# A change to a kernel

A Trainium2 kernel in raw Bass. Each change is traced through the code before it is run; then its result is given, and at the end why.

## The inputs

From the reference program:

~~~python
kernel_name = 'mk_cond_seq_d2_seqx_r4_13ce27'
~~~

The reference program's inputs, by name, type and shape:

~~~text
x: float32 [16, 256, 256]
cond_1024: float32 [16, 256]
mask_BxSxSx11_ik0: int32 [16, 256, 256, 11]
L0_cond_W_self: float32 [256, 512]
L0_cond_b_self: float32 [256]
L0_cond_w_bias: float32 [11]
L0_cond_b_bias: float32 []
L0_cond_Wq: float32 [2, 256, 256]
L0_cond_bq: float32 [2, 256]
L0_cond_Wk: float32 [2, 256, 256]
L0_cond_bk: float32 [2, 256]
L0_cond_Wout: float32 [2, 16, 16, 256]
L0_cond_bout: float32 [2, 256]
L1_cond_mat_qkv_w: float32 [768, 256]
L1_cond_q_bias: float32 [256]
L1_cond_v_bias: float32 [256]
L1_cond_scale_mul: float32 [1, 16, 1, 1]
L1_cond_proj_w: float32 [256, 256]
L1_cond_proj_b: float32 [256]
L1_cond_ada_w: float32 [1536, 256]
L1_cond_ada_b: float32 [1536]
L1_cond_fc1_w: float32 [1024, 256]
L1_cond_fc1_b: float32 [1024]
L1_cond_fc2_w: float32 [256, 1024]
L1_cond_fc2_b: float32 [256]
~~~

## The kernel

This version passes the check below. Parts that the changes do not touch are left out, as marked.

~~~python
from contextlib import ExitStack
import concourse.bass as bass
from concourse import mybir
from concourse.alu_op_type import AluOpType as ALU
F32 = mybir.dt.float32
BF16 = mybir.dt.bfloat16
F32R = mybir.dt.float32r
I32 = mybir.dt.int32
ACT = mybir.ActivationFunctionType
AX_X = mybir.AxisListType.X
P = 128
B, N, F = 16, 256, 256
T = N // P
C2 = F // P
H, HD = 16, 16
HT = P // HD
M, L = 20, 11
G4 = 4 * M
DFF = 1024
# ... lines 20 to 24 left out
SLOT = 16
NSLOT = 6
KROWS = NSLOT * SLOT
HH = T * 2 * H
# ... lines 29 to 31 left out
def ge(eng, sem, value):
    if not isinstance(value, int) or value > 0:
        eng.wait_ge(sem, value)
def turns(turn, eng, stages, first=0, last=B):
    def peeled(i):
        turn(*(i - back if 0 <= i - back < B else None for back in range(stages)), i % 2)
    for i in range(first, 5):
        peeled(i)
    with eng.Fori(0, (B - 6) // 2) as i:
        turn(*(i * 2 + 5 - back for back in range(stages)), 1)
        turn(*(i * 2 + 6 - back for back in range(stages)), 0)
    for i in range(B - 1, last):
        peeled(i)
# ... lines 45 to 48 left out
def build(nc, t):
    with ExitStack() as top:
        def alloc(scope, name, shape, dt=F32):
            return scope.enter_context(nc.sbuf_tensor(name, shape, dt))
        def sems(scope, *names):
            return [scope.enter_context(nc.semaphore(n)) for n in names]
        ps = top.enter_context(nc.psum_tensor("ps", [P, 8, 512], F32))
        x_res = alloc(top, "x_res", [P, B * T, F])
        ident = alloc(top, "ident", [P, P])
        ident_b = alloc(top, "ident_b", [P, P], BF16)
        ones = alloc(top, "ones", [P, P])
        neg_half = alloc(top, "neg_half", [P, 2 * T])
        ln_eps = alloc(top, "ln_eps", [P, 2 * T])
        zero = alloc(top, "zero", [P, 1])
# ... lines 63 to 70 stand in the diff
        b_proj = alloc(top, "b_proj", [P, C2])
        b_fc1 = alloc(top, "b_fc1", [P, DFF // P])
        b_fc2 = alloc(top, "b_fc2", [P, C2])
        head_scale = alloc(top, "head_scale", [P, H])
# ... lines 75 to 99 stand in the diff
            w_x = alloc(graph, "w_x", [P, C2, F])
            w_q = alloc(graph, "w_q", [P, 2, C2, F])
# ... lines 102 to 265 left out
            g = dict(
                x_res=x_res, ident=ident, ones=ones, head_of_row=head_of_row, w_x=w_x, w_q=w_q, b_self=b_self, b_q=b_q,
                b_out_sum=b_out_sum, w_label=w_label, b_label=b_label, q_cond=q_cond, k_all=k_all, v_all=v_all, xT=xT, adj=adj, ada=ada,
                w_ada=w_ada, b_ada=b_ada, silu=silu, ada_in=ada_in, xT_in=xT_in, adj_in=adj_in, ident_b=ident_b, ones_b=ones_b,
                neg_half=neg_half, ln_eps=ln_eps, w_qkv=w_qkv, w_proj=w_proj, bias_qk=bias_qk, b_v=b_v, b_proj=b_proj,
                head_scale=head_scale, late_weights=late_weights, LATE=LATE, place_offset=place_offset, stats=stats,
# ... lines 272 to 282 stand in the diff
    x_in = alloc(scope, "x_in", [P, 2, T, F])
    weighted = alloc(scope, "weighted", [P, E2 * L])
# ... lines 285 to 301 left out
def norm_stats(nc, x_res, b, stats, stats_made):
    for tt in range(T):
        nc.vector.bn_stats(stats[:, tt, :], x_res[:, bass.ds(b * T + tt, 1), :].rearrange("p a f -> p (a f)")).then_inc(stats_made, 1)
def norm_moments(nc, stats, mean_var, mv_made):
    for tt in range(T):
        nc.vector.bn_aggr(mean_var[:, tt, :], stats[:, tt, :]).then_inc(mv_made, 1)
def norm_root(pool, nc, b, mean_var, g, var_eps, rstd, mv_made, eps_made, rstd_made):
    pool.wait_ge(mv_made, T * (b + 1))
# ... lines 310 to 316 stand in the diff
    xT, adj, xT_in, adj_in = g["xT"], g["adj"], g["xT_in"], g["adj_in"]
    ada, w_ada, b_ada, silu, ada_in = g["ada"], g["w_ada"], g["b_ada"], g["silu"], g["ada_in"]
    (x_in, weighted, count, no_edge, label_bias, edge_bias, nz, cond, qT, k_blocks, v_masked, v_blocks, scores, row_max, total, inverse, weightT, mixT) = graph_buffers
    ident_b, ones_b = g["ident_b"], g["ones_b"]
    w_qkv, w_proj, bias_qk = g["w_qkv"], g["w_proj"], g["bias_qk"]
    b_v, b_proj, head_scale = g["b_v"], g["b_proj"], g["head_scale"]
    place_offset, row_head, rest, parts = g["place_offset"], g["row_head"], g["rest"], g["parts"]
    stats, mean_var, var_eps, rstd, x_hat, x1T = g["stats"], g["mean_var"], g["var_eps"], g["rstd"], g["x_hat"], g["x1T"]
    qk, squares, sum_sq, minus_half, root = g["qk"], g["squares"], g["sum_sq"], g["minus_half"], g["root"]
    root_sq, root_err, three_halves = g["root_sq"], g["root_err"], g["three_halves"]
    qkn = squares
    x_arrived = sems(scope, "x_in_arrived_even", "x_in_arrived_odd")
    (sums_mm, nz_made, cond_made, feat_mm, feat_out, q_mm, q_out, kb_made, vm_made, vt_mm,
     vb_made, cnt_made, lab_w, lab_made, neg_made, edge_made, aff_mm, aff_out, edge_max, shifted, weight_exp,
     sum_made, rec_made, norm_made, wT_mm, wT_out, mix_mm, mixT_made, out_mm, x_made, ada_mm, ada_out) = sems(
        scope, "sums_mm", "nz_made_g", "cond_made", "feat_mm", "feat_out", "q_mm", "q_out",
        "kb_made", "vm_made", "vt_mm", "vb_made", "cnt_made", "lab_w", "lab_made", "neg_made", "edge_made",
        "aff_mm", "aff_out", "edge_max", "shifted", "weight_exp", "sum_made", "rec_made", "norm_made", "wT_mm", "wT_out",
# ... lines 335 to 354 stand in the diff
     res_mm, res_made, ones_set, key_ones_in, gated_bias, seeded, pairs_made, blocks_made) = sems(
        scope, "stats_made", "mv_made", "eps_made", "rstd_made", "xhat_made", "xt_mm", "x1_out", "qk_mm", "qk_out", "v_mm",
        "v_out", "sq_made", "ss_made", "root_step", "qkn_made", "qkt_mm", "high_made", "rest_made", "mid_made", "low_made",
        "parts_out", "stack_in", "s_mm", "max_made_a", "m_mm", "m_out", "m_low_in", "m_high_in", "st_mm", "exp_made_a",
        "pv_mm_a", "os_out", "otok_mm", "den_made", "otok_made", "ot_mm", "ot_out", "proj_mm", "proj_out", "res_mm",
# ... lines 360 to 365 stand in the diff
    SLOTS = 10
    GROUPS = 8
    GROUPS_AT = ((), (0,), (1,), (2,), (3,), (4,), (5,), (6,), (7,), ())
    VALUES = (3, 4, 6, 9)
    QK_BANK, PV_BANK, SIDE, COLS = 2, 0, 5, 6
# ... lines 371 to 377 left out
    def _(sp):
# ... lines 379 to 421 left out
        sp.dma_start(x_in[:, 1], t["x"][(B - 1) * N:B * N, :].rearrange("(t p) f -> p t f", p=P)).then_inc(x_arrived[1], 16)
        put_part(0, 0, 0, high_made)
        put_part(0, 0, 1, mid_made)
# ... lines 425 to 431 stand in the diff
        def shift(b, par, d):
            pool.wait_ge(edge_max, 2 * b + d + 1)
            nc.gpsimd.tensor_tensor(scores[:, par, d], scores[:, par, d], row_max[:, d].unsqueeze(3).broadcast_to([P, T, H, M]),
                                    ALU.subtract).then_inc(shifted, 1)
        def normalise(b, par, d):
            pool.wait_ge(rec_made, 2 * b + d + 1)
            nc.gpsimd.tensor_tensor(scores[:, par, d], scores[:, par, d], inverse[:, d].unsqueeze(3).broadcast_to([P, T, H, M]),
                                    ALU.mult).then_inc(norm_made, 1)
# ... lines 440 to 481 left out
        def blocks_of_pairs(f, par):
# ... lines 483 to 493 left out
            for k in range(C2):
                nc.gpsimd.tensor_tensor(key_blocks[:, par, k], key_sums[:, k * KP:(k + 1) * KP].unsqueeze(1).broadcast_to([P, HT, KP]),
                                        row_head[:].unsqueeze(2).broadcast_to([P, HT, KP]), ALU.mult).then_inc(blocks_made, 1)
        def turn(f, b, c, d, par):
# ... lines 498 to 500 left out
            if f is not None:
                roots(f)
# ... lines 503 to 508 stand in the diff
        normalise(B - 1, 1, 0)
        normalise(B - 1, 1, 1)
        roots(0)
        pool.wait_ge(x_made, B)
        nc.gpsimd.memset(v_ones[:, :, :, :, HD:2 * HD], 1.0).then_inc(ones_set, 1)
# ... lines 514 to 520 stand in the diff
            act.wait_ge(shifted, 2 * b + d + 1)
# ... lines 522 to 557 left out
        def shift_scale(n, par, bank=SIDE):
            act.wait_ge(xt_mm, n + 1)
            ge(act, v_mm, n - 1)
            for k in range(C2):
                nc.scalar.activation(x1T[:, par, k, :], halves(ps, bank)[:, k, :], ACT.Identity,
                                     bias=ada[:, 4 * C2 + k, bass.ds(n, 1)],
                                     scale=ada[:, 2 * C2 + k, bass.ds(n, 1)]).then_inc(x1_out, 1)
# ... lines 565 to 589 left out
        def add_bias_v(d):
            act.wait_ge(ot_mm, d + 1)
            ge(act, proj_mm, d)
            for k in range(C2):
                nc.scalar.activation(oT[:, k, :], halves(ps, SIDE)[:, k, :], ACT.Identity, bias=b_v[:, k:k + 1]).then_inc(ot_out, 1)
        def gate(d):
            act.wait_ge(proj_mm, d + 1)
            ge(act, res_mm, d)
            if isinstance(d, int):
                ge(act, gated_bias, C2)
            for k in range(C2):
                nc.scalar.activation(projT[:, k, :], halves(ps, SIDE)[:, k, :], ACT.Identity, bias=b_gated[:, k, bass.ds(d, 1)],
                                     scale=ada[:, k, bass.ds(d, 1)]).then_inc(proj_out, 1)
# ... lines 603 to 612 left out
        def turn(f, b, c, d, par):
            for s in range(SLOTS):
# ... lines 615 to 618 left out
                if following(f) is not None and s == 4:
# ... lines 620 to 625 stand in the diff
                    add_bias_v(d)
# ... lines 627 to 632 left out
                if f is not None and s == 6:
                    high(f, par)
                if f is not None and s == 7:
# ... lines 636 to 641 stand in the diff
        exponentials(B - 1, 1, 0)
# ... lines 643 to 648 left out
        shift_scale(1, 1)
# ... lines 650 to 656 stand in the diff
            dve.wait_ge(x_made, n + 1)
            norm_stats(nc, x_res, n, stats, stats_made)
            dve.wait_ge(stats_made, T * (n + 1))
            norm_moments(nc, stats, mean_var, mv_made)
        def normalise(n):
            dve.wait_ge(rstd_made, n + 1)
            ge(dve, xt_mm, n)
            for tt in range(T):
                nc.vector.tensor_scalar(x_hat[:, tt, :], x_res[:, bass.ds(n * T + tt, 1), :].rearrange("p a f -> p (a f)"),
                                        mean_var[:, tt, 0:1], rstd[:, tt:tt + 1], ALU.subtract, ALU.mult).then_inc(xhat_made, 1)
# ... lines 667 to 777 left out
        def maxima(b, n):
# ... lines 779 to 781 left out
            dve.wait_ge(s_mm, GROUPS * b + n + 1)
# ... lines 783 to 785 left out
        def rests(f, par):
            for w in range(2):
# ... lines 788 to 796 stand in the diff
            for tt in range(T):
                nc.vector.tensor_tensor(o_tok[:, tt, :].rearrange("p (c h d) -> p h c d", c=C2, d=HD),
                                        places[:, tt, :, 0:HD].rearrange("p (h c) d -> p h c d", c=C2),
                                        denom[:, tt, :].rearrange("p (h c) -> p h c", c=C2).unsqueeze(3).broadcast_to([P, HT, C2, HD]),
                                        ALU.mult).then_inc(otok_made, 1)
        def residual(d):
            dve.wait_ge(res_mm, d + 1)
            x = x_res[:, bass.ds(d * T, T), :].rearrange("p t f -> p (t f)")
            nc.vector.tensor_tensor(x, ps[:, SIDE, :], x, ALU.add).then_inc(res_made, 1)
        def turn(f, b, c, d, par):
            ahead = following(f)
            for s in range(SLOTS):
# ... lines 809 to 828 left out
                if f is not None and s == 6:
# ... lines 830 to 835 stand in the diff
        take_qk(0, 0)
# ... lines 837 to 849 left out
        dve.wait_ge(g["late_weights"], g["LATE"])
# ... lines 851 to 857 stand in the diff
            pe.wait_ge(q_out, 4 * b + 2 * d + 2)
# ... lines 859 to 961 left out
        def norm_transposed(n, bank=SIDE):
            pe.wait_ge(xhat_made, T * (n + 1))
            ge(pe, v_out, n - 1)
            for tt in range(T):
                for k in range(C2):
                    mm = nc.tensor.transpose(halves(ps, bank)[:, k, tt * P:(tt + 1) * P], x_hat[:, tt, k * P:(k + 1) * P], ident[:])
            mm.then_inc(xt_mm, 1)
# ... lines 969 to 1027 left out
        def values(c, par, hg):
# ... lines 1029 to 1032 left out
            pe.wait_ge(exp_made, 8 * c + 2 * hg + 2)
            for kt in range(T):
                for j in range(4):
                    place = 4 * hg + j
                    mm = nc.tensor.matmul(halves(ps, PV_BANK)[32 * j:32 * j + 32, hg % 2, :],
                                          v_ones[:, par, kt, HT * (place % 2) + place // 2, :],
# ... lines 1039 to 1055 stand in the diff
            pe.wait_ge(v_out, min(d + 3, B) if isinstance(d, int) else d + 3)
# ... lines 1057 to 1064 left out
        def project(d):
            pe.wait_ge(ot_out, C2 * (d + 1))
            for m in range(C2):
                for k in range(C2):
                    mm = nc.tensor.matmul(halves(ps, SIDE)[:, m, :], w_proj[:, k, m * P:(m + 1) * P], oT[:, k, :],
                                          start=(k == 0), stop=(k == C2 - 1))
            mm.then_inc(proj_mm, 1)
        def residual(d):
            pe.wait_ge(proj_out, C2 * (d + 1))
            for tt in range(T):
                for k in range(C2):
                    mm = nc.tensor.transpose(ps[:, SIDE, (C2 * tt + k) * P:(C2 * tt + k + 1) * P], projT[:, k, tt * P:(tt + 1) * P],
                                             ident[:])
            mm.then_inc(res_mm, 1)
        def turn(f, b, c, d, par):
            for s in range(SLOTS):
# ... lines 1081 to 1102 left out
                if c is not None and s in VALUES:
# ... lines 1104 to 1109 stand in the diff
        weights_of(B - 2, 0, 0)
        pe.wait_ge(x_made, B - 2)
        raw_scores(B - 1, 1, 1)
        pe.wait_ge(g["late_weights"], g["LATE"])
# ... lines 1114 to 1124 left out
        weights_of(B - 1, 1, 1)
# ... lines 1126 to 1386 stand in the diff
           L0_cond_bq, L0_cond_Wk, L0_cond_bk, L0_cond_Wout, L0_cond_bout, L1_cond_mat_qkv_w, L1_cond_q_bias,
# ... lines 1388 to 1420 left out
~~~

## The check

Each version is built for the chip and then run in the instruction-level simulator with its race detector on. The run must end, and the outputs must be finite and agree with the reference within bounds. A version can fail by a data race, a semaphore race, a deadlock, NaN or inf, wrong values, a read of memory that it has not written, or a refusal by the build. The simulator fills memory that was never written with NaN and refuses most reads of bytes that still belong to an earlier tile.

## Change 1, to the kernel above

~~~diff
--- before.py
+++ after.py
@@ -63,8 +63,11 @@
         head_of_row = alloc(top, "head_of_row", [P, HT])
         w_qkv = alloc(top, "w_qkv", [P, C2, 3 * F])
         w_proj = alloc(top, "w_proj", [P, C2, F])
-        w_fc1 = alloc(top, "w_fc1", [P, C2, DFF])
-        w_fc2 = alloc(top, "w_fc2", [P, DFF // P, F])
+        with ExitStack() as loaded:
+            w_fc1 = alloc(loaded, "w_fc1", [P, C2, DFF])
+            w_fc2 = alloc(loaded, "w_fc2", [P, DFF // P, F])
+        w1_low = alloc(top, "w1_low", [P, C2 * DFF], F32R)
+        w2_low = alloc(top, "w2_low", [P, DFF * C2], F32R)
         ada = alloc(top, "ada", [P, 6 * C2, B])
         bias_qk = alloc(top, "bias_qk", [P, 2 * F])
         b_v = alloc(top, "b_v", [P, C2])
@@ -75,25 +78,26 @@
         place_offset = alloc(top, "place_offset", [HT, 2])
         late_weights, = sems(top, "late_weights")
         LATE = 9 * 16
-        stats = alloc(top, "stats", [P, T, 6])
-        mean_var = alloc(top, "mean_var", [P, T, 2])
-        var_eps = alloc(top, "var_eps", [P, T])
-        rstd = alloc(top, "rstd", [P, T])
-        x_hat = alloc(top, "x_hat", [P, T, F])
-        x1T = alloc(top, "x1T", [P, 2, C2, N])
-        qk = alloc(top, "qk", [P, T, 2 * F])
-        squares = alloc(top, "squares", [P, T, 2 * F])
-        sum_sq = alloc(top, "sum_sq", [P, HH])
-        minus_half = alloc(top, "minus_half", [P, HH])
-        root = [alloc(top, f"root{i}", [P, HH]) for i in range(2)]
-        root_sq = alloc(top, "root_sq", [P, HH])
-        root_err = alloc(top, "root_err", [P, HH])
-        three_halves = alloc(top, "three_halves", [P, HH])
-        row_head = alloc(top, "row_head", [P, HT])
-        rest = alloc(top, "rest", [P, 2, C2 * N])
-        w_ada = alloc(top, "w_ada", [P, C2, 6 * F])
+        early = top.enter_context(ExitStack())
+        stats = alloc(early, "stats", [P, T, 6])
+        mean_var = alloc(early, "mean_var", [P, T, 2])
+        var_eps = alloc(early, "var_eps", [P, T])
+        rstd = alloc(early, "rstd", [P, T])
+        x_hat = alloc(early, "x_hat", [P, T, F])
+        x1T = alloc(early, "x1T", [P, 2, C2, N])
+        qk = alloc(early, "qk", [P, T, 2 * F])
+        squares = alloc(early, "squares", [P, T, 2 * F])
+        sum_sq = alloc(early, "sum_sq", [P, HH])
+        minus_half = alloc(early, "minus_half", [P, HH])
+        root = [alloc(early, f"root{i}", [P, HH]) for i in range(2)]
+        root_sq = alloc(early, "root_sq", [P, HH])
+        root_err = alloc(early, "root_err", [P, HH])
+        three_halves = alloc(early, "three_halves", [P, HH])
+        row_head = alloc(early, "row_head", [P, HT])
+        rest = alloc(early, "rest", [P, 2, C2 * N])
+        w_ada = alloc(early, "w_ada", [P, C2, 6 * F])
         parts = w_ada[:].rearrange("p k n -> p (k n)").bitcast(BF16).rearrange("p (a w s n) -> p a w s n", a=2, w=2, s=3)
-        ones_b = alloc(top, "ones_b", [P, H * N * 2 // P], BF16)
+        ones_b = alloc(early, "ones_b", [P, H * N * 2 // P], BF16)
         ada_in, = sems(top, "ada_in")
         xT_in, adj_in = (sems(top, f"{n}_even", f"{n}_odd") for n in ("xT_in", "adj_in"))
         with ExitStack() as graph:
@@ -272,11 +276,9 @@
                 mean_var=mean_var, var_eps=var_eps, rstd=rstd, x_hat=x_hat, x1T=x1T, qk=qk, squares=squares, sum_sq=sum_sq,
                 minus_half=minus_half, root=root, root_sq=root_sq, root_err=root_err, three_halves=three_halves,
                 row_head=row_head, rest=rest, parts=parts)
-        with ExitStack() as attention:
-            graph_and_attention(nc, attention, t, alloc, sems, ps, g, graph_buffers)
-        with ExitStack() as ffn:
-            ffn_block(nc, ffn, t, alloc, sems, ps, dict(
-                x_res=x_res, ident=ident, neg_half=neg_half, ln_eps=ln_eps, zero=zero, w_fc1=w_fc1, w_fc2=w_fc2, ada=ada, b_fc1=b_fc1, b_fc2=b_fc2))
+        attention = top.enter_context(ExitStack())
+        g.update(zero=zero, w_fc1=w_fc1, w_fc2=w_fc2, w1_low=w1_low, w2_low=w2_low, b_fc1=b_fc1, b_fc2=b_fc2)
+        stages(nc, top, early, attention, t, alloc, sems, ps, g, graph_buffers)
 def halves(ps, bank):
     return ps[:, bank, :].rearrange("p (a n) -> p a n", a=2)
 def allocate_graph(alloc, scope):
@@ -310,7 +312,7 @@
     nc.gpsimd.tensor_tensor(var_eps[:], mean_var[:, :, 1], g["ln_eps"][:, 0:T], ALU.add).then_inc(eps_made, 1)
     pool.wait_ge(eps_made, b + 1)
     nc.gpsimd.tensor_tensor(rstd[:], var_eps[:], g["neg_half"][:, 0:T], ALU.pow).then_inc(rstd_made, 1)
-def graph_and_attention(nc, scope, t, alloc, sems, ps, g, graph_buffers):
+def stages(nc, scope, early, attention, t, alloc, sems, ps, g, graph_buffers):
     x_res, ident, ones, head_of_row = g["x_res"], g["ident"], g["ones"], g["head_of_row"]
     w_x, w_q, b_self, b_q, b_out_sum = g["w_x"], g["w_q"], g["b_self"], g["b_q"], g["b_out_sum"]
     w_label, b_label, q_cond, k_all, v_all = g["w_label"], g["b_label"], g["q_cond"], g["k_all"], g["v_all"]
@@ -335,20 +337,62 @@
         "mix_mm", "mixT_made", "out_mm", "x_made", "ada_mm", "ada_out")
     KP = (N + 2) // 3
     parts_dram = nc.dram_tensor("parts_dram", (2, HT, 3, HD, C2 * N), BF16, kind="Internal").ap()
-    key_sums = alloc(scope, "key_sums", [P, C2 * KP])
-    key_blocks = alloc(scope, "key_blocks", [P, 2, C2, HT, KP], BF16)
-    q_stack = alloc(scope, "q_stack", [KROWS + 1, 2, H, N], BF16)
-    k_stack = alloc(scope, "k_stack", [KROWS + 1, 2, H, N], BF16)
-    v_ones = alloc(scope, "v_ones", [P, 2, T, H, 2 * HD])
-    neg_max = alloc(scope, "neg_max", [P, T, H], BF16)
-    neg_maxT = alloc(scope, "neg_maxT", [HT, 2, N], BF16)
-    probsT = alloc(scope, "probsT", [P, 4, 1024])
-    o_sumsT = alloc(scope, "o_sumsT", [P, 2, 2 * N])
-    denom = alloc(scope, "denom", [P, T, H])
-    o_tok = alloc(scope, "o_tok", [P, T, F])
-    oT = alloc(scope, "oT", [P, C2, N])
-    projT = alloc(scope, "projT", [P, C2, N])
-    b_gated = alloc(scope, "b_gated", [P, C2, B])
+    key_sums = alloc(attention, "key_sums", [P, C2 * KP])
+    key_blocks = alloc(attention, "key_blocks", [P, 2, C2, HT, KP], BF16)
+    q_stack = alloc(attention, "q_stack", [KROWS + 1, 2, H, N], BF16)
+    k_stack = alloc(attention, "k_stack", [KROWS + 1, 2, H, N], BF16)
+    v_ones = alloc(attention, "v_ones", [P, 2, T, H, 2 * HD])
+    neg_max = alloc(attention, "neg_max", [P, T, H], BF16)
+    neg_maxT = alloc(attention, "neg_maxT", [HT, 2, N], BF16)
+    probsT = alloc(attention, "probsT", [P, 4, 1024])
+    o_sumsT = alloc(attention, "o_sumsT", [P, 2, 2 * N])
+    denom = alloc(attention, "denom", [P, T, H])
+    o_tok = alloc(attention, "o_tok", [P, T, F])
+    oT = alloc(attention, "oT", [P, C2, N])
+    projT = alloc(attention, "projT", [P, C2, N])
+    b_gated = alloc(attention, "b_gated", [P, C2, B])
+    w1_high = alloc(attention, "w1_high", [P, C2 * DFF], F32R)
+    attention.close()
+    early.close()
+    w_fc1, w_fc2, b_fc1, b_fc2 = g["w_fc1"], g["w_fc2"], g["b_fc1"], g["b_fc2"]
+    w1_low, w2_low = g["w1_low"], g["w2_low"]
+    DT = DFF // P
+    PAIRS = B // 2
+    TT = 2 * T
+    W = 2 * N
+    STEPS = PAIRS * DT
+    LAG, FC1_BANKS, RAW, H_SLOTS = 2, 3, 3, 4
+    LEAD = 2
+    FC1, FC2_BANK, XT_BANK, OUT_BANK = (1, 4, 0), 2, 6, 5
+    CHUNKS = 4
+    FIRST_AT = (5, 7)
+    OUT_AT = (2, 4)
+    NORM_AT = 3
+    stats_f = alloc(scope, "stats_f", [P, TT, 6])
+    mean_var_f = alloc(scope, "mean_var_f", [P, TT, 2])
+    var_eps_f = alloc(scope, "var_eps_f", [P, TT])
+    rstd_f = alloc(scope, "rstd_f", [P, TT])
+    x_hat_f = alloc(scope, "x_hat_f", [P, TT, F])
+    x2T = alloc(scope, "x2T", [P, C2, W])
+    x2_even = [alloc(scope, f"x2_{n}_even", [P, C2, W], F32R) for n in ("high", "low")]
+    w2_high = alloc(scope, "w2_high", [P, DFF * C2], F32R)
+    hidden = alloc(scope, "hidden", [P, RAW, W])
+    hidden_high = alloc(scope, "hidden_high", [P, H_SLOTS, W], F32R)
+    outT = alloc(scope, "outT_f", [P, C2, W])
+    result = alloc(scope, "result", [P, 2, T * F])
+    x2_odd = [alloc(scope, f"x2_{n}_odd", [P, C2, W], F32R) for n in ("high", "low")]
+    hidden_low = alloc(scope, "hidden_low", [P, H_SLOTS, W], F32R)
+    b2_gated = alloc(scope, "b2_gated", [P, B])
+    x2_parts = list(zip(x2_even, x2_odd))
+    hidden_parts = (hidden_high, hidden_low)
+    w1_parts = [w[:].rearrange("p (k n) -> p k n", k=C2) for w in (w1_high, w1_low)]
+    w2_parts = [w[:].rearrange("p (k n) -> p k n", n=F) for w in (w2_high, w2_low)]
+    (stats_made_f, mv_made_f, eps_made_f, rstd_made_f, xhat_made_f, xt_mm_f, x2_out, x2_high, x2_low, fc1_mm, gelu_made, h_high, h_low,
+     fc2_first, fc2_mm, gated_dve, gated_act, back_mm, result_made, w1_split, w2_split, b2_made) = sems(
+        scope, "stats_made_f", "mv_made_f", "eps_made_f", "rstd_made_f", "xhat_made_f", "xt_mm_f", "x2_out", "x2_high",
+        "x2_low", "fc1_mm", "gelu_made", "h_high", "h_low", "fc2_first", "fc2_mm", "gated_dve", "gated_act", "back_mm",
+        "result_made", "w1_split", "w2_split", "b2_made")
+    stored = sems(scope, "stored_even", "stored_odd")
     (stats_made, mv_made, eps_made, rstd_made, xhat_made, xt_mm, x1_out, qk_mm, qk_out, v_mm, v_out, sq_made, ss_made,
      root_step, qkn_made, qkt_mm, high_made, rest_made, mid_made, low_made, parts_out, stack_in, s_mm, max_made, m_mm, m_out,
      m_low_in, m_high_in, st_mm, exp_made, pv_mm, os_out, otok_mm, den_made, otok_made, ot_mm, ot_out, proj_mm, proj_out,
@@ -360,6 +404,10 @@
         "res_made", "ones_set", "key_ones_in", "gated_bias", "seeded", "pairs_made", "blocks_made")
     m_row_in = (m_low_in, m_high_in)
     block = scope.enter_context(nc.Block())
+    def half(x, h):
+        return x[:, h * N:(h + 1) * N]
+    def xt_bank(n, k):
+        return XT_BANK + k if n else FC1[k]
     ADA_AT = (0, 1)
     def feat_at(b):
         return x_res[:, bass.ds(b * T, T), :]
@@ -425,7 +473,13 @@
         sp.wait_ge(x_made, B)
         sp.dma_start(k_stack[KROWS:KROWS + 1].rearrange("o a h n -> o (a h n)").rearrange("o (p e) -> o p e", p=P),
                      ones_b[:]).then_inc(key_ones_in, 16)
-        turns(turn, sp, 4, first=1, last=B + 3)
+        turns(turn, sp, 4, first=1, last=B + 2)
+        for b in range(B):
+            sp.wait_ge(result_made, b + 1)
+            sp.dma_start(t["out"][b * N:(b + 1) * N, :].rearrange("(t p) f -> p t f", p=P),
+                         result[:, b % 2, :].rearrange("p (t f) -> p t f", t=T)).then_inc(stored[b % 2], 16)
+        for par in range(2):
+            sp.wait_ge(stored[par], 16 * (B // 2))
     @block.gpsimd
     def _(pool):
         own = head_of_row[:].unsqueeze(2).broadcast_to([P, HT, M])
@@ -503,6 +557,26 @@
                 blocks_of_pairs(f, par)
                 low_part(f, par, 0)
                 low_part(f, par, 1)
+            if isinstance(c, int) and c == B - 2:
+                pool.wait_ge(g["late_weights"], g["LATE"])
+                split(w_fc1, w1_high, w1_low, w1_split)
+                ffn_root(0)
+            if isinstance(c, int) and c == B - 1:
+                pool.wait_ge(parts_out, 6 * 16 * B)
+                pool.wait_ge(s_mm, GROUPS * B)
+                split(w_fc2, w2_high, w2_low, w2_split)
+        def ffn_root(n):
+            pool.wait_ge(mv_made_f, TT * (n + 1))
+            nc.gpsimd.tensor_tensor(var_eps_f[:], mean_var_f[:, :, 1], g["ln_eps"][:], ALU.add).then_inc(eps_made_f, 1)
+            pool.wait_ge(eps_made_f, n + 1)
+            nc.gpsimd.tensor_tensor(rstd_f[:], var_eps_f[:], g["neg_half"][:], ALU.pow).then_inc(rstd_made_f, 1)
+        def split(w, high, low, made):
+            whole = w[:].rearrange("p k n -> p (k n)")
+            for c in range(CHUNKS):
+                at = slice(c * 2 * N, (c + 1) * 2 * N)
+                nc.gpsimd.tensor_copy(high[:, at], whole[:, at]).then_inc(made, 1)
+                pool.wait_ge(made, 2 * c + 1)
+                nc.gpsimd.tensor_tensor(low[:, at], whole[:, at], high[:, at], ALU.subtract).then_inc(made, 1)
         shift(B - 1, 1, 0)
         norm_root(pool, nc, 1, mean_var, g, var_eps, rstd, mv_made, eps_made, rstd_made)
         shift(B - 1, 1, 1)
@@ -514,7 +588,17 @@
         blocks_of_pairs(0, 0)
         low_part(0, 0, 0)
         low_part(0, 0, 1)
-        turns(turn, pool, 4, first=1, last=B + 3)
+        turns(turn, pool, 4, first=1, last=B + 2)
+        pool.wait_ge(st_mm, 8 * B)
+        for n in range(1, PAIRS):
+            ffn_root(n)
+            for k in range(C2):
+                pool.wait_ge(x2_out, 2 * C2 * n + 2 * (k + 1))
+                ge(pool, fc1_mm, DT * (n - 1))
+                nc.gpsimd.tensor_copy(x2_parts[0][n % 2][:, k, :], x2T[:, k, :]).then_inc(x2_high, 1)
+                pool.wait_ge(x2_high, C2 * n + k + 1)
+                nc.gpsimd.tensor_tensor(x2_parts[1][n % 2][:, k, :], x2T[:, k, :], x2_parts[0][n % 2][:, k, :],
+                                        ALU.subtract).then_inc(x2_low, 1)
     @block.scalar
     def _(act):
         def exponentials(b, par, d):
@@ -620,6 +704,9 @@
                     shift_scale(following(f), 1 - par)
                 if c is not None and s < 8:
                     probabilities(c, s)
+                if isinstance(c, int) and c == B - 1 and s == 2:
+                    act.wait_ge(s_mm, GROUPS * B)
+                    ffn_scale(0)
                 if c is not None and s == 0:
                     take_maxima(c, 1)
                 if d is not None and s == 4:
@@ -636,6 +723,23 @@
                     mid(f, par)
             if c is not None:
                 take_sums(c, 1)
+        def ffn_scale(n):
+            act.wait_ge(xt_mm_f, n + 1)
+            ge(act, x2_low, C2 * n)
+            for k in range(C2):
+                for h in range(2):
+                    b = 2 * n + h
+                    nc.scalar.activation(half(x2T[:, k, :], h), half(ps[:, xt_bank(n, k), :], h), ACT.Identity,
+                                         bias=ada[:, 5 * C2 + k, b:b + 1], scale=ada[:, 3 * C2 + k, b:b + 1]).then_inc(x2_out, 1)
+        def ffn_gate(n):
+            act.wait_ge(fc2_mm, DT * (n + 1))
+            ge(act, back_mm, 2 * n)
+            if n == 0:
+                act.wait_ge(b2_made, 1)
+            for h in range(2):
+                b = 2 * n + h
+                nc.scalar.activation(half(outT[:, 1, :], h), half(ps[:, FC2_BANK + 1, :], h), ACT.Identity,
+                                     bias=b2_gated[:, b:b + 1], scale=ada[:, C2 + 1, b:b + 1]).then_inc(gated_act, 1)
         act.wait_ge(ada_out, 6 * C2)
         shift_scale(0, 0, QK_BANK + 1)
         take_weights(B - 2, 0)
@@ -650,7 +754,24 @@
         take_weights(B - 1, 1)
         high(0, 0)
         mid(0, 0)
-        turns(turn, act, 4, first=1, last=B + 3)
+        turns(turn, act, 4, first=1, last=B + 2)
+        for s in range(STEPS):
+            n, m = s // DT, s % DT
+            act.wait_ge(fc1_mm, s + 1)
+            ge(act, h_low, s - RAW + 1)
+            nc.scalar.activation(hidden[:, s % RAW, :], ps[:, FC1[s % FC1_BANKS], :], ACT.Gelu, bias=b_fc1[:, m:m + 1]).then_inc(gelu_made, 1)
+            act.wait_ge(gelu_made, s + 1)
+            ge(act, fc2_mm, s - H_SLOTS + 1)
+            nc.scalar.activation(hidden_parts[0][:, s % H_SLOTS, :], hidden[:, s % RAW, :], ACT.Copy).then_inc(h_high, 1)
+            if s == 2:
+                add_bias_v(B - 1)
+            if s == 3:
+                gate(B - 1)
+            if m == 1 and n > 0:
+                ffn_gate(n - 1)
+            if m == NORM_AT and n + 1 < PAIRS:
+                ffn_scale(n + 1)
+        ffn_gate(PAIRS - 1)
     @block.vector
     def _(dve):
         def moments(n):
@@ -788,9 +909,9 @@
                 dve.wait_ge(high_made, 2 * f + w + 1)
                 ge(dve, low_made, 2 * f)
                 nc.vector.tensor_tensor(rest[:, w, :], ps[:, QK_BANK + 1 - w, :], parts[:, par, w, 0, :], ALU.subtract).then_inc(rest_made, 1)
-        def divide(d):
+        def divide(d, bank=QK_BANK):
             dve.wait_ge(otok_mm, d + 1)
-            places = ps[:, QK_BANK:QK_BANK + 2, :].rearrange("p t (g d) -> p t g d", d=2 * HD)
+            places = ps[:, bank:bank + 2, :].rearrange("p t (g d) -> p t g d", d=2 * HD)
             nc.vector.reciprocal(denom[:], places[:, :, :, HD]).then_inc(den_made, 1)
             dve.wait_ge(den_made, d + 1)
             ge(dve, ot_mm, d)
@@ -830,6 +951,54 @@
                     rests(f, par)
                 if d is not None and s == 8:
                     residual(d)
+                if isinstance(c, int) and c == B - 2 and s == 9:
+                    statistics(0)
+                    ffn_moments(0)
+                if isinstance(c, int) and c == B - 1:
+                    if s == 0:
+                        dve.wait_ge(s_mm, GROUPS * B)
+                        dve.wait_ge(parts_out, 6 * 16 * B)
+                        dve.wait_ge(low_made, 2 * B)
+                        ffn_normalise(0)
+                        nc.vector.tensor_scalar(b2_gated[:], ada[:, C2 + 1, :], b_fc2[:, 1:2], None, ALU.mult).then_inc(b2_made, 1)
+                    if s == 3:
+                        first_x2(0)
+                        first_x2(1)
+        def statistics(n):
+            for tt in range(TT):
+                nc.vector.bn_stats(stats_f[:, tt, :], x_res[:, n * TT + tt, :]).then_inc(stats_made_f, 1)
+        def ffn_moments(n):
+            dve.wait_ge(stats_made_f, TT * (n + 1))
+            for tt in range(TT):
+                nc.vector.bn_aggr(mean_var_f[:, tt, :], stats_f[:, tt, :]).then_inc(mv_made_f, 1)
+        def ffn_normalise(n):
+            dve.wait_ge(rstd_made_f, n + 1)
+            ge(dve, xt_mm_f, n)
+            for tt in range(TT):
+                nc.vector.tensor_scalar(x_hat_f[:, tt, :], x_res[:, n * TT + tt, :], mean_var_f[:, tt, 0:1], rstd_f[:, tt:tt + 1],
+                                        ALU.subtract, ALU.mult).then_inc(xhat_made_f, 1)
+        def first_x2(k):
+            dve.wait_ge(x2_out, 2 * (k + 1))
+            nc.vector.tensor_copy(x2_parts[0][0][:, k, :], x2T[:, k, :]).then_inc(x2_high, 1)
+            dve.wait_ge(x2_high, k + 1)
+            nc.vector.tensor_tensor(x2_parts[1][0][:, k, :], x2T[:, k, :], x2_parts[0][0][:, k, :], ALU.subtract).then_inc(x2_low, 1)
+        def low_of_hidden(s):
+            dve.wait_ge(h_high, s + 1)
+            ge(dve, fc2_mm, s - H_SLOTS + 1)
+            nc.vector.tensor_tensor(hidden_parts[1][:, s % H_SLOTS, :], hidden[:, s % RAW, :], hidden_parts[0][:, s % H_SLOTS, :],
+                                    ALU.subtract).then_inc(h_low, 1)
+        def ffn_gate(n):
+            dve.wait_ge(fc2_first, n + 1)
+            ge(dve, back_mm, 2 * n)
+            for h in range(2):
+                b = 2 * n + h
+                nc.vector.tensor_scalar(half(outT[:, 0, :], h), half(ps[:, FC2_BANK, :], h), b_fc2[:, 0:1], ada[:, C2, b:b + 1],
+                                        ALU.add, ALU.mult).then_inc(gated_dve, 1)
+        def add_residual(b):
+            dve.wait_ge(back_mm, b + 1)
+            ge(dve, stored[b % 2], 16 * (b // 2))
+            nc.vector.tensor_tensor(result[:, b % 2, :], ps[:, OUT_BANK, :], x_res[:, b * T:(b + 1) * T, :].rearrange("p t f -> p (t f)"),
+                                    ALU.add).then_inc(result_made, 1)
         graph_scores(B - 1, 1, 0)
         moments(1)
         graph_scores(B - 1, 1, 1)
@@ -851,7 +1020,28 @@
         for k in range(C2):
             nc.vector.tensor_scalar(b_gated[:, k, :], ada[:, k, :], b_proj[:, k:k + 1], None, ALU.mult).then_inc(gated_bias, 1)
         rests(0, 0)
-        turns(turn, dve, 4, first=1, last=B + 3)
+        turns(turn, dve, 4, first=1, last=B + 2)
+        for s in range(STEPS):
+            n, m = s // DT, s % DT
+            if m == 1 and n > 0:
+                ffn_gate(n - 1)
+            if m in (3, 5) and n > 0:
+                add_residual(2 * (n - 1) + (m - 3) // 2)
+            low_of_hidden(s)
+            if s == 1:
+                divide(B - 1, COLS)
+            if s == 4:
+                residual(B - 1)
+            if n + 1 < PAIRS:
+                if m == 0:
+                    statistics(n + 1)
+                if m == 1:
+                    ffn_moments(n + 1)
+                if m == 2:
+                    ffn_normalise(n + 1)
+        ffn_gate(PAIRS - 1)
+        add_residual(B - 2)
+        add_residual(B - 1)
     @block.tensor
     def _(pe):
         def raw_scores(b, par, d):
@@ -1039,17 +1229,19 @@
                                           probsT[:, (2 * hg + j // 2) % 4, (j % 2) * 2 * N + kt * N:(j % 2) * 2 * N + (kt + 1) * N],
                                           start=(kt == 0), stop=(kt == T - 1))
             mm.then_inc(pv_mm, 1)
-        def output_tokens(d, f):
+        def output_tokens(d, f, bank=QK_BANK):
             pe.wait_ge(os_out, 2 * (d + 1))
             if f is not None:
                 pe.wait_ge(qk_out, T * (f + 1))
             else:
                 pe.wait_ge(rest_made, 2 * B)
                 ge(pe, otok_made, T * d)
+                if bank == COLS:
+                    pe.wait_ge(exp_made, 8 * B)
             for tt in range(T):
                 for hg in range(4):
                     o = (hg % 2) * N + tt * P
-                    mm = nc.tensor.transpose(ps[:, QK_BANK + tt, hg * P:(hg + 1) * P], o_sumsT[:, hg // 2, o:o + P], ident[:])
+                    mm = nc.tensor.transpose(ps[:, bank + tt, hg * P:(hg + 1) * P], o_sumsT[:, hg // 2, o:o + P], ident[:])
             mm.then_inc(otok_mm, 1)
         def output_channels(d, f):
             pe.wait_ge(otok_made, T * (d + 1))
@@ -1104,6 +1296,64 @@
                     values(c, par, VALUES.index(s))
                 if d is not None and s == 7:
                     residual(d)
+                if isinstance(c, int) and c == B - 1:
+                    if s == 1:
+                        ffn_norm(0)
+                    if s in FIRST_AT:
+                        first(FIRST_AT.index(s))
+        PASSES = ((0, 0), (0, 1), (1, 0))
+        def ffn_norm(n):
+            pe.wait_ge(xhat_made_f, TT * (n + 1))
+            if n == 0:
+                pe.wait_ge(m_out, 2 * B)
+            if n == 1:
+                pe.wait_ge(otok_made, T * B)
+            ge(pe, x2_out, 2 * C2 * n)
+            for k in range(C2):
+                for tt in range(TT):
+                    mm = nc.tensor.transpose(ps[:, xt_bank(n, k), tt * P:(tt + 1) * P], x_hat_f[:, tt, k * P:(k + 1) * P], ident[:])
+            mm.then_inc(xt_mm_f, 1)
+        def first(s):
+            n, m = s // DT, s % DT
+            if m == 0:
+                pe.wait_ge(x2_high, C2 * (n + 1))
+                pe.wait_ge(x2_low, C2 * (n + 1))
+            if s == 0:
+                pe.wait_ge(w1_split, 2 * CHUNKS)
+            if s == LEAD:
+                pe.wait_ge(os_out, 2 * B)
+            ge(pe, gelu_made, s - FC1_BANKS + 1)
+            for k in range(C2):
+                for i, j in PASSES:
+                    mm = nc.tensor.matmul(ps[:, FC1[s % FC1_BANKS], :], w1_parts[i][:, k, m * P:(m + 1) * P], x2_parts[j][n % 2][:, k, :],
+                                          start=(k == 0 and i + j == 0), stop=(k == C2 - 1 and i == 1))
+            mm.then_inc(fc1_mm, 1)
+        def second(s):
+            n, m = s // DT, s % DT
+            pe.wait_ge(h_high, s + 1)
+            pe.wait_ge(h_low, s + 1)
+            if s == 0:
+                pe.wait_ge(w2_split, 2 * CHUNKS)
+            for k in range(C2):
+                if m == 0:
+                    ge(pe, gated_act if k else gated_dve, 2 * n)
+                for i, j in PASSES:
+                    mm = nc.tensor.matmul(ps[:, FC2_BANK + k, :], w2_parts[i][:, m, k * P:(k + 1) * P], hidden_parts[j][:, s % H_SLOTS, :],
+                                          start=(m == 0 and i + j == 0), stop=(m == DT - 1 and i == 1))
+                if m == DT - 1 and k == 0:
+                    mm.then_inc(fc2_first, 1)
+            mm.then_inc(fc2_mm, 1)
+        def back_to_tokens(b):
+            pe.wait_ge(gated_dve, 2 * (b // 2) + b % 2 + 1)
+            pe.wait_ge(gated_act, 2 * (b // 2) + b % 2 + 1)
+            ge(pe, result_made, b)
+            if b == 0:
+                pe.wait_ge(res_made, B)
+            for tt in range(T):
+                for k in range(C2):
+                    o = (b % 2) * N + tt * P
+                    mm = nc.tensor.transpose(ps[:, OUT_BANK, (C2 * tt + k) * P:(C2 * tt + k + 1) * P], outT[:, k, o:o + P], ident[:])
+            mm.then_inc(back_mm, 1)
         raw_scores(B - 1, 1, 0)
         pe.wait_ge(q_out, 2 * C2 * B)
         norm_transposed(0, QK_BANK + 1)
@@ -1126,261 +1376,25 @@
         graph_channels(B - 1, 1, B)
         graph_tokens(B - 1, B)
         split_qk(0, None)
-        turns(turn, pe, 4, first=1, last=B + 3)
-def ffn_block(nc, scope, t, alloc, sems, ps, g):
-    x_res, ident, ada = g["x_res"], g["ident"], g["ada"]
-    w_fc1, w_fc2, b_fc1, b_fc2 = g["w_fc1"], g["w_fc2"], g["b_fc1"], g["b_fc2"]
-    DT = DFF // P
-    PAIRS = B // 2
-    TT = 2 * T
-    W = 2 * N
-    STEPS = PAIRS * DT
-    LAG, FC1_BANKS, RAW, SLOTS = 2, 3, 3, 4
-    FC2_BANK, XT_BANK, OUT_BANK = 3, 5, 7
-    CHUNK = 2
-    OUT_AT = (2, 4)
-    NORM_AT = 3
-    stats = alloc(scope, "stats_f", [P, TT, 6])
-    mean_var = alloc(scope, "mean_var_f", [P, TT, 2])
-    var_eps = alloc(scope, "var_eps_f", [P, TT])
-    rstd = alloc(scope, "rstd_f", [P, TT])
-    x_hat = alloc(scope, "x_hat_f", [P, TT, F])
-    w1_parts = [alloc(scope, f"w1_{n}", [P, C2, DFF], F32R) for n in ("high", "low")]
-    w2_parts = [alloc(scope, f"w2_{n}", [P, DT, F], F32R) for n in ("high", "low")]
-    x2T = alloc(scope, "x2T", [P, C2, W])
-    x2_parts = [alloc(scope, f"x2_{n}", [P, 2, C2, W], F32R) for n in ("high", "low")]
-    hidden = alloc(scope, "hidden", [P, RAW, W])
-    hidden_parts = [alloc(scope, f"hidden_{n}", [P, SLOTS, W], F32R) for n in ("high", "low")]
-    b2_gated = alloc(scope, "b2_gated", [P, B])
-    outT = alloc(scope, "outT_f", [P, C2, W])
-    result = alloc(scope, "result", [P, 2, T * F])
-    (stats_made, mv_made, eps_made, rstd_made, xhat_made, xt_mm, x2_out, x2_high, x2_low, fc1_mm, gelu_made, h_high, h_low,
-     fc2_first, fc2_mm, gated_dve, gated_act, out_mm, result_made, w1_high, w1_low, w2_high, w2_low, b2_made) = sems(
-        scope, "stats_made_f", "mv_made_f", "eps_made_f", "rstd_made_f", "xhat_made_f", "xt_mm_f", "x2_out", "x2_high",
-        "x2_low", "fc1_mm", "gelu_made", "h_high", "h_low", "fc2_first", "fc2_mm", "gated_dve", "gated_act", "out_mm_f",
-        "result_made", "w1_high", "w1_low", "w2_high", "w2_low", "b2_made")
-    stored = sems(scope, "stored_even", "stored_odd")
-    block = scope.enter_context(nc.Block())
-    def w1_chunk(w, c):
-        return w[:, :, c * CHUNK * P:(c + 1) * CHUNK * P]
-    def w2_chunk(w, c):
-        return w[:, c * CHUNK:(c + 1) * CHUNK, :]
-    def half(x, h):
-        return x[:, h * N:(h + 1) * N]
-    @block.sync
-    def _(sp):
-        for b in range(B):
-            sp.wait_ge(result_made, b + 1)
-            sp.dma_start(t["out"][b * N:(b + 1) * N, :].rearrange("(t p) f -> p t f", p=P),
-                         result[:, b % 2, :].rearrange("p (t f) -> p t f", t=T)).then_inc(stored[b % 2], 16)
-        for par in range(2):
-            sp.wait_ge(stored[par], 16 * (B // 2))
-    @block.gpsimd
-    def _(pool):
-        def root(n):
-            pool.wait_ge(mv_made, TT * (n + 1))
-            nc.gpsimd.tensor_tensor(var_eps[:], mean_var[:, :, 1], g["ln_eps"][:], ALU.add).then_inc(eps_made, 1)
-            pool.wait_ge(eps_made, n + 1)
-            nc.gpsimd.tensor_tensor(rstd[:], var_eps[:], g["neg_half"][:], ALU.pow).then_inc(rstd_made, 1)
-        root(0)
-        for n in range(1, PAIRS):
-            root(n)
-            for k in range(C2):
-                pool.wait_ge(x2_out, 2 * C2 * n + 2 * (k + 1))
-                ge(pool, fc1_mm, DT * (n - 1))
-                nc.gpsimd.tensor_copy(x2_parts[0][:, n % 2, k, :], x2T[:, k, :]).then_inc(x2_high, 1)
-                pool.wait_ge(x2_high, C2 * n + k + 1)
-                nc.gpsimd.tensor_tensor(x2_parts[1][:, n % 2, k, :], x2T[:, k, :], x2_parts[0][:, n % 2, k, :],
-                                        ALU.subtract).then_inc(x2_low, 1)
-    @block.scalar
-    def _(act):
-        def shift_scale(n):
-            act.wait_ge(xt_mm, n + 1)
-            ge(act, x2_low, C2 * n)
-            for k in range(C2):
-                for h in range(2):
-                    b = 2 * n + h
-                    nc.scalar.activation(half(x2T[:, k, :], h), half(ps[:, XT_BANK + k, :], h), ACT.Identity,
-                                         bias=ada[:, 5 * C2 + k, b:b + 1], scale=ada[:, 3 * C2 + k, b:b + 1]).then_inc(x2_out, 1)
-        def gate(n):
-            act.wait_ge(fc2_mm, DT * (n + 1))
-            ge(act, out_mm, 2 * n)
-            if n == 0:
-                act.wait_ge(b2_made, 1)
-            for h in range(2):
-                b = 2 * n + h
-                nc.scalar.activation(half(outT[:, 1, :], h), half(ps[:, FC2_BANK + 1, :], h), ACT.Identity,
-                                     bias=b2_gated[:, b:b + 1], scale=ada[:, C2 + 1, b:b + 1]).then_inc(gated_act, 1)
-        def w1_up(c):
-            nc.scalar.activation(w1_chunk(w1_parts[0], c), w1_chunk(w_fc1, c), ACT.Copy).then_inc(w1_high, 1)
-        def w2_up(c):
-            nc.scalar.activation(w2_chunk(w2_parts[0], c), w2_chunk(w_fc2, c), ACT.Copy).then_inc(w2_high, 1)
-        w1_up(0)
-        w1_up(1)
-        shift_scale(0)
-        for s in range(STEPS):
-            n, m = s // DT, s % DT
-            act.wait_ge(fc1_mm, s + 1)
-            ge(act, h_low, s - RAW + 1)
-            nc.scalar.activation(hidden[:, s % RAW, :], ps[:, s % FC1_BANKS, :], ACT.Gelu, bias=b_fc1[:, m:m + 1]).then_inc(gelu_made, 1)
-            act.wait_ge(gelu_made, s + 1)
-            ge(act, fc2_mm, s - SLOTS + 1)
-            nc.scalar.activation(hidden_parts[0][:, s % SLOTS, :], hidden[:, s % RAW, :], ACT.Copy).then_inc(h_high, 1)
-            if s == 0:
-                w2_up(0)
-                w1_up(2)
-            if s == 1:
-                w2_up(1)
-                w1_up(3)
-            if s == 3:
-                w2_up(2)
-            if s == 5:
-                w2_up(3)
-            if m == 1 and n > 0:
-                gate(n - 1)
-            if m == NORM_AT and n + 1 < PAIRS:
-                shift_scale(n + 1)
-        gate(PAIRS - 1)
-    @block.vector
-    def _(dve):
-        def statistics(n):
-            for tt in range(TT):
-                nc.vector.bn_stats(stats[:, tt, :], x_res[:, n * TT + tt, :]).then_inc(stats_made, 1)
-        def moments(n):
-            dve.wait_ge(stats_made, TT * (n + 1))
-            for tt in range(TT):
-                nc.vector.bn_aggr(mean_var[:, tt, :], stats[:, tt, :]).then_inc(mv_made, 1)
-        def normalise(n):
-            dve.wait_ge(rstd_made, n + 1)
-            ge(dve, xt_mm, n)
-            for tt in range(TT):
-                nc.vector.tensor_scalar(x_hat[:, tt, :], x_res[:, n * TT + tt, :], mean_var[:, tt, 0:1], rstd[:, tt:tt + 1],
-                                        ALU.subtract, ALU.mult).then_inc(xhat_made, 1)
-        def w1_down(c):
-            dve.wait_ge(w1_high, c + 1)
-            nc.vector.tensor_tensor(w1_chunk(w1_parts[1], c), w1_chunk(w_fc1, c), w1_chunk(w1_parts[0], c),
-                                    ALU.subtract).then_inc(w1_low, 1)
-        def w2_down(c):
-            dve.wait_ge(w2_high, c + 1)
-            nc.vector.tensor_tensor(w2_chunk(w2_parts[1], c), w2_chunk(w_fc2, c), w2_chunk(w2_parts[0], c),
-                                    ALU.subtract).then_inc(w2_low, 1)
-        def first_x2(k):
-            dve.wait_ge(x2_out, 2 * (k + 1))
-            nc.vector.tensor_copy(x2_parts[0][:, 0, k, :], x2T[:, k, :]).then_inc(x2_high, 1)
-            dve.wait_ge(x2_high, k + 1)
-            nc.vector.tensor_tensor(x2_parts[1][:, 0, k, :], x2T[:, k, :], x2_parts[0][:, 0, k, :], ALU.subtract).then_inc(x2_low, 1)
-        def hidden_low(s):
-            dve.wait_ge(h_high, s + 1)
-            ge(dve, fc2_mm, s - SLOTS + 1)
-            nc.vector.tensor_tensor(hidden_parts[1][:, s % SLOTS, :], hidden[:, s % RAW, :], hidden_parts[0][:, s % SLOTS, :],
-                                    ALU.subtract).then_inc(h_low, 1)
-        def gate(n):
-            dve.wait_ge(fc2_first, n + 1)
-            ge(dve, out_mm, 2 * n)
-            for h in range(2):
-                b = 2 * n + h
-                nc.vector.tensor_scalar(half(outT[:, 0, :], h), half(ps[:, FC2_BANK, :], h), b_fc2[:, 0:1], ada[:, C2, b:b + 1],
-                                        ALU.add, ALU.mult).then_inc(gated_dve, 1)
-        def add_residual(b):
-            dve.wait_ge(out_mm, b + 1)
-            ge(dve, stored[b % 2], 16 * (b // 2))
-            nc.vector.tensor_tensor(result[:, b % 2, :], ps[:, OUT_BANK, :], x_res[:, b * T:(b + 1) * T, :].rearrange("p t f -> p (t f)"),
-                                    ALU.add).then_inc(result_made, 1)
-        statistics(0)
-        moments(0)
-        nc.vector.tensor_scalar(b2_gated[:], ada[:, C2 + 1, :], b_fc2[:, 1:2], None, ALU.mult).then_inc(b2_made, 1)
-        w1_down(0)
-        normalise(0)
-        w1_down(1)
-        first_x2(0)
-        first_x2(1)
-        for s in range(STEPS):
-            n, m = s // DT, s % DT
-            if m == 1 and n > 0:
-                gate(n - 1)
-            if m in (3, 5) and n > 0:
-                add_residual(2 * (n - 1) + (m - 3) // 2)
-            hidden_low(s)
-            if s == 0:
-                w2_down(0)
-                w1_down(2)
-            if s == 1:
-                w2_down(1)
-                w1_down(3)
-            if s == 3:
-                w2_down(2)
-            if s == 5:
-                w2_down(3)
-            if n + 1 < PAIRS:
-                if m == 0:
-                    statistics(n + 1)
-                if m == 1:
-                    moments(n + 1)
-                if m == 2:
-                    normalise(n + 1)
-        gate(PAIRS - 1)
-        add_residual(B - 2)
-        add_residual(B - 1)
-    @block.tensor
-    def _(pe):
-        PASSES = ((0, 0), (0, 1), (1, 0))
-        def norm_transposed(n):
-            pe.wait_ge(xhat_made, TT * (n + 1))
-            ge(pe, x2_out, 2 * C2 * n)
-            for k in range(C2):
-                for tt in range(TT):
-                    mm = nc.tensor.transpose(ps[:, XT_BANK + k, tt * P:(tt + 1) * P], x_hat[:, tt, k * P:(k + 1) * P], ident[:])
-            mm.then_inc(xt_mm, 1)
-        def first(s):
-            n, m = s // DT, s % DT
-            if m == 0:
-                pe.wait_ge(x2_high, C2 * (n + 1))
-                pe.wait_ge(x2_low, C2 * (n + 1))
-            if n == 0 and m % CHUNK == 0:
-                pe.wait_ge(w1_high, m // CHUNK + 1)
-                pe.wait_ge(w1_low, m // CHUNK + 1)
-            ge(pe, gelu_made, s - FC1_BANKS + 1)
-            for k in range(C2):
-                for i, j in PASSES:
-                    mm = nc.tensor.matmul(ps[:, s % FC1_BANKS, :], w1_parts[i][:, k, m * P:(m + 1) * P], x2_parts[j][:, n % 2, k, :],
-                                          start=(k == 0 and i + j == 0), stop=(k == C2 - 1 and i == 1))
-            mm.then_inc(fc1_mm, 1)
-        def second(s):
-            n, m = s // DT, s % DT
-            pe.wait_ge(h_high, s + 1)
-            pe.wait_ge(h_low, s + 1)
-            if n == 0 and m % CHUNK == 0:
-                pe.wait_ge(w2_high, m // CHUNK + 1)
-                pe.wait_ge(w2_low, m // CHUNK + 1)
-            for k in range(C2):
-                if m == 0:
-                    ge(pe, gated_act if k else gated_dve, 2 * n)
-                for i, j in PASSES:
-                    mm = nc.tensor.matmul(ps[:, FC2_BANK + k, :], w2_parts[i][:, m, k * P:(k + 1) * P], hidden_parts[j][:, s % SLOTS, :],
-                                          start=(m == 0 and i + j == 0), stop=(m == DT - 1 and i == 1))
-                if m == DT - 1 and k == 0:
-                    mm.then_inc(fc2_first, 1)
-            mm.then_inc(fc2_mm, 1)
-        def back_to_tokens(b):
-            pe.wait_ge(gated_dve, 2 * (b // 2) + b % 2 + 1)
-            pe.wait_ge(gated_act, 2 * (b // 2) + b % 2 + 1)
-            ge(pe, result_made, b)
-            for tt in range(T):
-                for k in range(C2):
-                    o = (b % 2) * N + tt * P
-                    mm = nc.tensor.transpose(ps[:, OUT_BANK, (C2 * tt + k) * P:(C2 * tt + k + 1) * P], outT[:, k, o:o + P], ident[:])
-            mm.then_inc(out_mm, 1)
-        norm_transposed(0)
-        for s in range(STEPS + LAG):
+        turns(turn, pe, 4, first=1, last=B + 2)
+        for s in range(LEAD, STEPS + LAG):
             n, m = s // DT, s % DT
             if s < STEPS:
                 first(s)
+            if s == 2:
+                output_tokens(B - 1, None, COLS)
+            if s == 3:
+                output_channels(B - 1, None)
+            if s == 4:
+                project(B - 1)
+            if s == 5:
+                residual(B - 1)
             if s >= LAG:
                 second(s - LAG)
             if m in OUT_AT and 0 < n < PAIRS:
                 back_to_tokens(2 * (n - 1) + OUT_AT.index(m))
             if m == NORM_AT and n + 1 < PAIRS:
-                norm_transposed(n + 1)
+                ffn_norm(n + 1)
         back_to_tokens(B - 2)
         back_to_tokens(B - 1)
 def kernel(x, cond_1024, mask_BxSxSx11_ik0, L0_cond_W_self, L0_cond_b_self, L0_cond_w_bias, L0_cond_b_bias, L0_cond_Wq,
~~~

### Trace

1. The diff in order.
- Top: `w_fc1`, `w_fc2` move to a scope `loaded` that closes at once; `w1_low`, `w2_low` (F32R, 8192 B each) follow.
- `stats` … `ones_b` move to scope `early`.
- The two stage scopes become one call, `stages`, with scopes `early`, `attention` and one Block.
- `key_sums` … `b_gated` go to `attention`, plus `w1_high`; then both scopes close and the FFN buffers and 24 semaphores are allocated.
- SP: last turn dropped, output stores appended. Pool: `ffn_root`, `split`, x2 parts. ACT: `ffn_scale`, `ffn_gate`, Gelu loop. DVE: statistics, normalise, `b2_gated`, hidden low, residuals. PE: `ffn_norm`, `first`, `second`, `back_to_tokens`, and the last attention output through COLS.
- The old `ffn_block` with its barrier goes away.

2. Does `w1_low` lie exactly over `w_fc1`? `w_fc1` is 2*1024*4 = 8192 B and `w1_low` is 2048*4 = 8192 B, in the same order, so each low part lies over its own weight. In `split`, chunk 0 copies columns 0:512 to `high`, waits `made >= 1`, and writes `whole - high` over those same columns. Chunk 3 ends at 2048 and waits for 7. Each wait needs both the earlier subtraction and the new copy. Later chunks are still untouched. The load is guarded by `pool.wait_ge(g["late_weights"], g["LATE"])`; what feeds that count is left out.

3. Turn range: `last=B + 2` makes the final turn i = 17, with f None, b None, c = 15, d = 14, par = 1. Turn 16 has b = 15, c = 14. Sample 15 as d is handled later by `output_tokens(B - 1, None, COLS)`, `divide(B - 1, COLS)`, `add_bias_v(B - 1)`, `gate(B - 1)` and `residual(B - 1)`. No sample is lost. The new `c == B - 2` and `c == B - 1` tests meet integers, since turns 15 to 17 are peeled.

4. Layout, in bytes per partition from the base of `early`. The early tensors: `x_hat` 80-2128, `x1T` 2128-6224, `qk` 6224-10320, `squares` 10320-14416, small ones to 16240, `rest` 16240-20336, `w_ada`/`parts` 20336-32624, `ones_b` 32624-32752. The graph scope is closed before attention begins, so attention starts at 32752: `key_sums` (688) to 33440, `key_blocks` (5504) to 38944, `q_stack` 38944-55328, `k_stack` 55328-71712, `v_ones` to 79904, and so on, `b_gated` to 107872, `w1_high` 107872-116064.

5. FFN from the same base: small ones to 160, `x_hat_f` 160-4256, `x2T` to 8352, `x2_even` to 16544, `w2_high` to 24736, `hidden` to 30880, `hidden_high` to 39072, `outT` to 43168, `result` to 47264, `x2_odd` to 55456, `hidden_low` 55456-63648, `b2_gated` 63648-63712. `w1_high` is far above 63712 and is not overlaid. The persistent tensors printed come to roughly 64 KB, so the new attention peak stays well below the roughly 208 KiB usable.

6. Are the early buffers dead when overwritten? `statistics(0)` runs on DVE at turn 16, after the last normalisation and moments (f ended at 15); by then DVE has waited for `rstd_made` from the pool and for an `otok_mm` that PE raises after its own wait for the last `xhat_made`, so `stats`, `mean_var`, `rstd` are finished. `ffn_normalise(0)` covers `x_hat` and half of `x1T`; the wait on `s_mm >= 128` puts it behind the scores of sample 15, which need its q and k. `split(w_fc2, ...)` covers `rest` and part of `parts` and waits for `parts_out, 6 * 16 * B` and `s_mm`. These close by printed waits. V matmul detail is in left-out lines.

7. What of the stacks? `q_stack` and `k_stack` are [97, 2, H, N] bf16, 8192 B per parity. `k_stack` parity 0 is 55328-63520 and parity 1 is 63520-71712. One pass appears to read them: the transposed scores counted by `st_mm`, which feed the exponentials of stage c. The row of ones sent to `k_stack[KROWS:KROWS + 1]` and the maximum row sent in on `m_low_in`/`m_high_in` fit that pass. The new pool code also guards its `x2_odd` writes, which lie over `q_stack` and the first 128 B of `k_stack`, by `pool.wait_ge(st_mm, 8 * B)`.

8. `hidden_low` ends in parity 1's first 128 B (slot 3). Its first writer waits for `h_high, s + 1`, which ACT raises only after all its turns, hence after every exponential and `st_mm`. That closes. `hidden_high`, `outT` and `result` are written after those turns as well.

9. `b2_gated`, 63648-63712: it lies in `k_stack` parity 1, head slot 0 (63520-64032), key columns 64 to 96. Who holds parity 1 then? Sample 15, loaded at turn 16 and used as c at turn 17 with par 1. The write is `nc.vector.tensor_scalar(b2_gated[:], ada[:, C2 + 1, :], b_fc2[:, 1:2], ...)` inside `if s == 0:` of turn 17. The waits ahead of it are `s_mm, GROUPS * B`, `parts_out, 6 * 16 * B`, `low_made, 2 * B`, then `rstd_made_f`. None names `st_mm` or an exponential of sample 15.

10. Could the transposed scores of sample 15 be over by then by some other chain? `take_maxima(c, 1)` on ACT runs at slot 0 of turn 17, so at least part of the maxima for sample 15 only leaves PSUM in that turn, and `probabilities(c, s)` runs over slots 0 to 7. DVE is not made to wait for them. `rstd_made_f` comes from the pool at the end of turn 16, `c == 14`, so it carries nothing of sample 15's transposed pass either. The engines are independent, as the Trainium skill's architecture page states, and synchronise only by semaphores. The PE read and this write are therefore unordered.

11. Does padding rescue it? With each tensor rounded to 32 B, `k_stack` parity 1 starts at 63616 and `b2_gated` at 63680-63744. With 64 B rounding, they are at 63744 and 63872. Both keep the overlap inside head 0. The write covers all 128 partitions, so it includes the 97 rows of the stack. If the write lands first, 32 keys of one head are replaced by fp32 patterns read as bf16, so wrong values or inf could follow too.

12. PSUM: FC1 banks 1, 4, 0, FC2 banks 2 and 3, XT 6 and 7, OUT 5. `first` at s = 2 into bank 0 waits `os_out, 2 * B`; `ffn_norm(0)` into banks 1 and 4 waits `m_out, 2 * B`, and `ffn_norm(1)` into banks 6 and 7 waits `otok_made, T * B`. `output_tokens` into COLS waits `exp_made, 8 * B`. `back_to_tokens(0)` into bank 5 waits `res_made, B`. Nothing open in the printed lines.

13. Progress: `first(0)` needs `x2_low`, from DVE slot 3, from ACT slot 2, from PE slot 1, from DVE slot 0. Each is earlier on its queue, and `w1_split` is issued before turn 17. No cycle is visible.

14. Weighing: the one fault found is the `b2_gated` write at slot 0 of turn 17 over keys of sample 15 still to be read by PE, with no wait on `st_mm`. The transposed-score lines themselves are left out, but the `st_mm` guard in the pool code and the ones row point to a `k_stack` read there. Forecast: the race detector reports the DVE write against the PE read, ahead of any value check.

Verdict before the run: it fails with a data race (chance of passing: 14 in 100).

### Result

The version failed with a data race.

~~~text
RaceCondition: Single-core race (core 0)
WRITE(b2_gated) without proper synchronization with prior op READ(k_stack) which is PE instruction #2729, but this WRITE is only synchronized with PE instructions through #2720.
Prior Instruction I-6434 :  PE Matmult wait:S[exp_made_a]>=120 out=[dt.float32@ps_set+3072:[[4096, 128], [1, 256]]] in=[dt.bfloat16@q_stack_set+4096:[[8192, 97], [1, 256]], dt.bfloat16@k_stack_set+4096:[[8192, 97], [1, 128]]] start_tensor_calc=True stop_tensor_calc=True tile_size=(128, 128) tile_position=(0, 0) 
Current Instruction I-3996 : DVE TensorScalarPtr out=[dt.float32@b2_gated_set:[[16, 128], [1, 16]]] in=[dt.float32@ada_set+48:[[192, 128], [1, 16]], dt.float32@b_fc2_set+1:[[2, 128], [1, 1]]] op0=AluOpType.mult reverse0=False op1=AluOpType.bypass reverse1=False apply_transpose=False is_tensor_scalar_addr=False is_scalar_tensor_tensor=False is_tensor_tensor_scan=False negate_second_output=False  update:S[b2_made]++1
~~~

## Trying a fix

Step 9 found it: the write of `b2_gated` at slot 0 of turn 17 meets the PE read of `k_stack` at element 4096, parity 1, head 0, sample 15. DVE is ordered only through PE #2720, the read is #2729. Step 8 shows the ordering needed: an `h_high` wait before the write.

~~~diff
--- before.py
+++ after.py
@@ -961,5 +961,4 @@
                         dve.wait_ge(low_made, 2 * B)
                         ffn_normalise(0)
-                        nc.vector.tensor_scalar(b2_gated[:], ada[:, C2 + 1, :], b_fc2[:, 1:2], None, ALU.mult).then_inc(b2_made, 1)
                     if s == 3:
                         first_x2(0)
@@ -1029,4 +1028,6 @@
                 add_residual(2 * (n - 1) + (m - 3) // 2)
             low_of_hidden(s)
+            if s == 0:
+                nc.vector.tensor_scalar(b2_gated[:], ada[:, C2 + 1, :], b_fc2[:, 1:2], None, ALU.mult).then_inc(b2_made, 1)
             if s == 1:
                 divide(B - 1, COLS)
~~~

After `low_of_hidden(0)` DVE has waited for `h_high` 1, which ACT raises only after its turns and so after the last exponentials, hence after the transposed scores. Its only printed waiter, `ffn_gate(0)` on ACT, comes at step 9 of the Gelu loop and needs nothing that depends on it earlier. Counts and space stay the same. The remaining risk is a second overlay or PSUM race in lines left out, which the first report hid. Chance of passing: 77 in 100.

The patched version passed the check.

The run confirms that the write is now ordered behind the read of `k_stack`; the patched version was not run on a chip. The patch cures the fault and leaves the layout alone. `b2_gated` is no longer made during turn 17. "hence after the transposed scores" rests on left-out ACT lines, so it was a guess there, which the pass bears out. No other printed place needs mending.

## Why change 1 failed

The rule comes from the skill's architecture page: engines order only through semaphores. Here the wait on the raw scores of sample 15 says nothing of its transposed scores, because PE issues those later (#2729, past #2720). In the passing kernel this write sat in `ffn_block`, with its own Block after the attention Block.

A chip could overwrite keys before the read, so its result could be wrong too (not run).

The trace in hindsight. The forecast was right. Steps 9 and 10 decided it. Step 11 is false in one number: with 64 B rounding "they are at 63744 and 63872", but `b2_gated` would start at 63808 and end at 63872; the overlap in head 0 stays. Steps 7, 10 and 14 rested on left-out transposed-score lines, and the message settles that PE reads the stacks there. Whether the allocator pads remains open. The trace named no second fault, and the patched version showed none.

To carry over. When a change drops the barrier between two stages and lays new buffers over old ones, add up the offsets of even the smallest buffer. For each write made before the old stage ends, find the ordering, by a wait or a chain of waits, behind the last reads and writes of exactly those bytes.
